# A change to a kernel

A Trainium2 kernel in raw Bass. Each change is traced through the code before it is run; then its result is given, and at the end why.

## The inputs

From the reference program:

~~~python
kernel_name = 'mk_gnn_ffn_d2_gnn_r64_b6c7a0'
~~~

The reference program's inputs, by name, type and shape:

~~~text
x: float32 [20000, 256]
src: int32 [10000]
dst: int32 [10000]
edge_attr_16: float32 [10000, 16]
edge_attr_4: float32 [10000, 4]
L0_gnn_W: float32 [4, 256, 64]
L0_gnn_a_src: float32 [4, 64]
L0_gnn_a_dst: float32 [4, 64]
L0_ffn_gate_w: float32 [256, 8]
L0_ffn_gate_b: float32 [8]
L0_ffn_w1: float32 [8, 256, 1024]
L0_ffn_b1: float32 [8, 1024]
L0_ffn_w2: float32 [8, 1024, 256]
L0_ffn_b2: float32 [8, 256]
L1_gnn_W_up0: float32 [64, 64]
L1_gnn_W_up1: float32 [64, 64]
L1_gnn_M1: float32 [16, 64]
L1_gnn_M2: float32 [64, 64]
L1_gnn_M3: float32 [64, 64]
L1_gnn_M4: float32 [64, 256]
L1_gnn_W_lin0: float32 [64, 64]
L1_gnn_W_lin1: float32 [64, 64]
L1_gnn_Wsc0: float32 [64, 64]
L1_gnn_Wsc1: float32 [64, 64]
L1_gnn_Wc0: float32 [64, 5]
L1_gnn_Wc1: float32 [64, 4]
L1_gnn_WB0: float32 [64, 64]
L1_gnn_WB1: float32 [64, 64]
L1_gnn_gamma0: float32 [64]
L1_gnn_beta0: float32 [64]
L1_gnn_gamma1: float32 [64]
L1_ffn_attention_mask: float32 [8, 1, 1, 64]
L1_ffn_wr: float32 [256, 1]
L1_ffn_br: float32 [1]
L1_ffn_w1: float32 [256, 1024]
L1_ffn_b1: float32 [1024]
L1_ffn_w2: float32 [1024, 256]
L1_ffn_b2: float32 [256]
~~~

## The kernel

This version passes the check below. Parts that the changes do not touch are left out, as marked.

~~~python
import itertools
from contextlib import ExitStack
import concourse.bass as bass
from concourse import mybir
F32 = mybir.dt.float32
BF16 = mybir.dt.bfloat16
I32 = mybir.dt.int32
U32 = mybir.dt.uint32
ALU = mybir.AluOpType
ACT = mybir.ActivationFunctionType
AX = mybir.AxisListType
P = 128
# ... lines 13 to 18 left out
NT = NG * G
# ... lines 20 to 25 left out
EXPERTS = 8
HID = 1024
CAP = 3125
FT = 5
# ... lines 30 to 38 left out
ROWS = 125
GN = 4
GC = GN * ROWS
SUPERS = (1, 1, 2, 4, 4, 4, 8, 8, 8)
GAT_IN = HEADS + C
class Tally:
    def __init__(self, sem, step=1):
        self.sem, self.step = sem, step
        self.base, self.i, self.per, self.n = 0, 0, 0, 0
    def add(self, k=1):
# ... lines 49 to 56 left out
def wait(eng, tally, less=0):
    v = tally.now(less)
    if not isinstance(v, int) or v > 0:
        eng.wait_ge(tally.sem, v)
def rounds(eng, n, body, *tallies, lead=1):
    for t in tallies:
        t.base, t.n, t.per = t.base + t.n, 0, 0
# ... lines 64 to 80 left out
        t.base, t.i, t.per, t.n = t.base + n * t.per, 0, 0, 0
class Banks:
    def __init__(self, banks, full, empty):
        self.banks, self.full, self.empty = banks, full, empty
# ... lines 85 to 98 left out
        bank = self.banks[t.n // t.step % len(self.banks)]
# ... lines 100 to 102 left out
class Stage:
# ... lines 104 to 113 left out
    def sb(self, name, shape, dt=F32):
        return self.ctx.enter_context(self.nc.sbuf_tensor(f"{self.tag}_{name}", shape, dt))
    def sem(self, name):
        self.used.append(self.nc.alloc_semaphore(name=f"{self.tag}_{name}"))
        return self.used[-1]
    def sems(self, name, n=2):
        return [self.sem(f"{name}{k}") for k in range(n)]
    def banks(self, name, first, n, psum):
        return Banks([psum[k] for k in range(first, first + n)], self.sem(f"{name}_full"), self.sem(f"{name}_empty"))
def hold(eng, passed):
    eng.sem_inc(passed, 1)
def ln_stats(dve, own, passed, rows, st, mv, tiles, ready):
    for j in range(tiles):
        last = dve.bn_stats(st[:, j, :], rows[:, j, :])
    last.then_inc(own.sem, 1)
    wait(dve, own.add())
    hold(dve, passed)
    for j in range(tiles):
        last = dve.bn_aggr(mv[:, j, :], st[:, j, :])
# ... lines 133 to 136 left out
def ln_apply(dve, own, deviation, rows, mv, sd, out, tiles, ready):
    wait(dve, deviation.add())
    dve.reciprocal(sd[:, :], sd[:, :]).then_inc(own.sem, 1)
    wait(dve, own.add())
    for j in range(tiles):
        last = dve.tensor_scalar(out[:, j, :], rows[:, j, :], mv[:, j, 0:1], sd[:, j:j + 1],
                                 ALU.subtract, ALU.mult)
# ... lines 144 to 152 left out
def stage_edges(nc, d, s, psum):
    NS, ND, NH, NR = 4, 6, 3, 3
# ... lines 155 to 159 left out
    tiles = lambda n: min(G, -(-E // P) - n * G)
    landed = lambda n, per: 16 * per * sum(tiles(i) for i in range(n % 4, n + 1, 4))
    with Stage(nc, "ge") as m:
# ... lines 163 to 169 left out
        same = [m.sb(f"same{b}", [P, G, P]) for b in range(2)]
        run = [m.sb(f"run{b}", [P, G, HEADS, EW]) for b in range(2)]
        agg = [m.sb(f"agg{b}", [P, G, C]) for b in range(LA)]
        row = [m.sb(f"row{b}", [P, GR], I32) for b in range(NR)]
# ... lines 174 to 181 left out
        st, mv, sd = m.sb("st", [P, 2, 2 * G, 6]), m.sb("mv", [P, 2, 2 * G, 2]), m.sb("sd", [P, 3, 2 * G])
# ... lines 183 to 185 left out
        more, back, ids32 = m.sb("more", [P, ET]), m.sb("back", [P, ET]), m.sb("ids32", [P, ET])
        tids, tlast, before = m.sb("tids", [T, 4], I32), m.sb("tlast", [T, T], I32), m.sb("before", [T, T])
# ... lines 188 to 190 left out
        first, last, joined = (m.sb(n, [T, HEADS, EW]) for n in ("first", "last", "joined"))
        best, wf, wt = m.sb("best", [T, HEADS]), m.sb("wf", [T, HEADS]), m.sb("wt", [T, HEADS, T])
        frec, fout = m.sb("frec", [T, HEADS]), m.sb("fout", [T, C])
        idx_in, c_in, w_in, copied = m.sem("idx_in"), m.sem("c_in"), m.sem("w_in"), m.sem("copied")
        zeroed, filled = m.sem("zeroed"), m.sem("filled")
        gathered, rows_in = m.sems("gathered", 4), m.sems("rows_in", NR)
        own, mean_full, w_ready, ends_ready = m.sem("own"), m.sem("mean_full"), m.sem("w_ready"), m.sem("ends_ready")
        xt_full, xt_empty, h_full, h_empty = m.sem("xt_full"), m.sem("xt_empty"), m.sem("h_full"), m.sem("h_empty")
        stats_ready, sd_ready, sc_ready, sc_turned = m.sem("stats_ready"), m.sem("sd_ready"), m.sem("sc_ready"), m.sem("sc_turned")
        shifted, exps, ex_turned, msg_ready = m.sem("shifted"), m.sem("exps"), m.sem("ex_turned"), m.sem("msg_ready")
        sum_full, sum_empty, agg_ready, agg_out = m.sem("sum_full"), m.sem("sum_empty"), m.sem("agg_ready"), m.sems("agg_out", 4)
        ends_out, tops_out = m.sems("ends_out"), m.sems("tops_out")
        joins_in, weighed, weigh_turned, wt_ready, joined_up, fout_ready, fout_out, xf_in = (
            m.sem(n) for n in ("joins_in", "weighed", "weigh_turned", "wt_ready", "joined_up", "fout_ready", "fout_out", "xf_in"))
        turned, hb, sb, scb, exb = psum[0:2], psum[2:4], psum[4:6], psum[6], psum[7]
# ... lines 206 to 210 left out
        with nc.Block() as block:
            @block.sync
            def _(sp):
# ... lines 214 to 221 left out
                def rows(n):
                    if n >= NR:
                        sp.wait_ge(msg_ready, n - NR + 1)
                    sp.dma_start(row[n % NR][:, :], d["dst_rows"][:, n * GR:(n + 1) * GR]).then_inc(rows_in[n % NR], 16)
# ... lines 226 to 246 left out
            def _(pool):
# ... lines 248 to 250 left out
                for n in range(EG + LAG):
                    if n < EG:
                        if n >= NS:
                            pool.wait_ge(xt_full, 4 * (n - NS + 1))
                            pool.wait_ge(stats_ready, n - NS + 1)
# ... lines 256 to 286 left out
            def _(dve):
                chain = Tally(own)
                def then(ins):
                    ins.then_inc(own, 1)
# ... lines 291 to 320 left out
                def stats(n):
# ... lines 322 to 327 left out
                    last_.then_inc(stats_ready, 1)
                def score(n):
                    r = sd[:, n % 3, :]
                    dve.wait_ge(sd_ready, n + 1)
# ... lines 332 to 346 left out
                def messages(n):
# ... lines 348 to 356 left out
                    dve.wait_ge(rows_in[n % NR], 16 * (n // NR + 1))
# ... lines 358 to 402 left out
            def _(act):
# ... lines 404 to 409 left out
                def turn(n):
                    for end, t in ((0, xts), (1, xtd)):
                        for k in range(2):
# ... lines 413 to 416 left out
                            act.activation(t[n % 2][:, k, :], turned[q % 2][:, :], ACT.Copy).then_inc(xt_empty, 1)
# ... lines 418 to 429 left out
                for n in range(EG + 3):
# ... lines 431 to 436 left out
                    if n < EG:
                        hidden(n, 0)
                        hidden(n, 1)
                        act.wait_ge(stats_ready, n + 1)
                        act.activation(sd[:, n % 3, :], mv[:, n % 2, :, 1], ACT.Sqrt, bias=s.eps[:, 0:1]).then_inc(sd_ready, 1)
# ... lines 442 to 453 left out
            def _(pe):
# ... lines 455 to 483 left out
                def turn_scores(n):
# ... lines 485 to 487 left out
                    pe.transpose(scb[0:4 * G, 0:P], sc[:, n % 2, :, :].rearrange("p j h -> p (j h)"), s.ident[:, :]).then_inc(sc_turned, 1)
                def turn_exps(n):
# ... lines 490 to 492 left out
                    pe.transpose(exb[:, 0:4 * G], ex[n % 2][:, :], s.ident[0:4 * G, 0:4 * G]).then_inc(ex_turned, 1)
# ... lines 494 to 519 left out
def stage_route(nc, d, s, psum):
    NB = 6
    R_IN = 16
    NS = 4
# ... lines 524 to 536 left out
    with Stage(nc, "rt") as m:
        rows = [m.sb(f"rows{b}", [P, G, C]) for b in range(NB)]
# ... lines 539 to 542 left out
        st, mv, sd = m.sb("st", [P, NT, 6]), m.sb("mv", [P, NT, 2]), m.sb("sd", [P, NT])
# ... lines 544 to 551 left out
        rank, base, gate_b = (m.sb(n, [P, EXPERTS]) for n in ("rank", "base", "gate_b"))
# ... lines 553 to 558 left out
        m_in, rbf_in, r_out, comp_in = m.sem("m_in"), m.sems("rbf_in"), m.sems("r_out", NS), m.sems("comp_in", NS)
        radial_full, radial_empty = m.sem("radial_full"), m.sem("radial_empty")
        scaled_ready = m.sem("scaled_ready")
        c_in, rows_in = m.sem("c_in"), m.sems("rows_in", NB)
        own, stats_done, aggr_done, sd_ready = m.sem("own"), m.sem("stats_done"), m.sem("aggr_done"), m.sem("sd_ready")
        mean_full, gc_ready, shifted, exps, hot_ready, counted, slots_ready = (
            m.sem(n) for n in ("mean_full", "gc_ready", "shifted", "exps", "hot_ready", "counted", "slots_ready"))
        sent = m.sems("sent")
        xt_full, xt_empty, lt_full, lt_empty, back_done, lg_empty = (
            m.sem(n) for n in ("xt_full", "xt_empty", "lt_full", "lt_empty", "back_done", "lg_empty"))
        turned, radial, flat, lgb, cnt = psum[0:3], psum[3], psum[4], psum[5:7], psum[7]
# ... lines 570 to 572 left out
        with nc.Block() as block:
            @block.sync
            def _(sp):
                def rows_in_of(g):
                    if g >= NB:
                        sp.wait_ge(xt_full, 2 * (g - NB + 1))
                        sp.wait_ge(stats_done, g - NB + 1)
                    sp.dma_start(rows[g % NB][:, :, :], group_rows(g)).then_inc(rows_in[g % NB], 16)
                def radial_in(u):
# ... lines 582 to 586 left out
                    for c in range(4):
                        sp.dma_start(comp[u % NS][c % 2 * H1:(c % 2 + 1) * H1, c // 2, :],
                                     d["sh_row"][c:c + 1, u * GR:(u + 1) * GR].to_broadcast([H1, GR])).then_inc(comp_in[u % NS], 16)
# ... lines 590 to 630 left out
            def _(dve):
                chain = Tally(own)
                def then(ins):
                    ins.then_inc(own, 1)
# ... lines 635 to 645 left out
                def stats(g):
                    dve.wait_ge(rows_in[g % NB], 16 * (g // NB + 1))
# ... lines 648 to 655 left out
                def logits(q):
                    t, z = columns(q), SUPERS[q] * G
                    dve.wait_ge(sd_ready, q + 1)
# ... lines 659 to 713 left out
            def _(act):
                def turn(g):
                    for k in range(2):
# ... lines 717 to 719 left out
                        act.activation(xt[g % 4][:, k, :], turned[(2 * g + k) % 3][:, :], ACT.Copy).then_inc(xt_empty, 1)
# ... lines 721 to 725 left out
                def radial_layer(u, k):
# ... lines 727 to 730 left out
                    act.activation(out[:, :], radial[0:P if k == 2 else H1, :], ACT.Silu).then_inc(radial_empty, 1)
                for n in range(NG + 9):
# ... lines 733 to 746 left out
                    if n in ends:
# ... lines 748 to 750 left out
                        act.activation(sd[:, t], mv[:, t, 1], ACT.Sqrt, bias=s.eps[:, 0:1]).then_inc(sd_ready, 1)
            @block.tensor
            def _(pe):
# ... lines 754 to 759 left out
                def turn(g):
                    pe.wait_ge(rows_in[g % NB], 16 * (g // NB + 1))
# ... lines 762 to 792 left out
                def radial_layer(u, k):
# ... lines 794 to 801 left out
                    pe.matmul(radial[0:P if k == 2 else H1, :], w[:, :], src[:, :], start=True, stop=True).then_inc(radial_full, 1)
# ... lines 803 to 818 left out
def stage_ffn(nc, d, s, psum, moe):
# ... lines 820 to 822 left out
    R = XB if moe else 4
# ... lines 824 to 828 left out
    with Stage(nc, tag) as m:
        tab = [m.sb(f"tab{r}", [P, FT, 2], I32) for r in range(R)] if moe else []
        rows = [m.sb(f"rows{r}", [P, FT, C]) for r in range(R)]
# ... lines 832 to 849 left out
        st, mv, sd = m.sb("st", [P, FT, 6]), m.sb("mv", [P, 2, FT, 2]), m.sb("sd", [P, 2, FT])
        safe = m.sb("safe", [P, FT, C]) if moe else None
        low = m.sb("low", [P, FT, C]) if moe else None
        tab_in, rows_in, scattered = m.sems("tab_in", R), m.sems("rows_in", R), m.sems("scattered", R)
        (w_in, zeroed, stats_ready, sd_ready, xn_ready, own, y_ready, w1_high, w2_high, w1_split, w2_split, x_split, h_split) = (
            m.sem(n) for n in ("w_in", "zeroed", "stats_ready", "sd_ready", "xn_ready", "own", "y_ready",
# ... lines 856 to 858 left out
        zeros_made, filled = m.sem("zeros_made"), m.sem("filled")
        turned = m.banks("turned", 0, 2, psum)
# ... lines 861 to 869 left out
        with nc.Block() as block:
# ... lines 871 to 900 left out
            def _(pool):
# ... lines 902 to 908 left out
                def gather(i, k):
# ... lines 910 to 916 left out
                    for j in range(FT):
                        for t, src in ((rows[r], d["X"] if moe else d["base"]),) + (() if moe else ((mk[r], d["factors"]),)):
                            pool.indirect_dma_start(
                                out=t[:, j, :], out_offset=None, in_=src,
                                in_offset=bass.IndirectOffsetOnAxis(ap=entry(i, k, j, 0), axis=0),
                                bounds_check=(NP if moe else N) - 1, oob_is_err=False).then_inc(rows_in[r], 16)
# ... lines 923 to 944 left out
            def _(act):
# ... lines 946 to 953 left out
                def body(i):
                    for k in range(M):
# ... lines 956 to 963 left out
                        for j in range(FT):
                            for t in range(2 * j, min(2 * j + 2, FT)):
# ... lines 966 to 968 left out
                                act.activation(x[0][:, :, n], bank, ACT.Copy).then_inc(turned.empty, 1)
# ... lines 970 to 999 left out
            def _(dve):
# ... lines 1001 to 1004 left out
                def then(ins):
                    ins.then_inc(own, 1)
# ... lines 1007 to 1030 left out
                def finish(k):
                    r, z = k % R, y[k % 2]
                    if moe:
# ... lines 1034 to 1038 left out
                        dve.tensor_scalar(low[:, :, :].bitcast(U32), z[:, :, :], 0.0, 0.0, ALU.mult, ALU.is_equal).then_inc(own, 1)
# ... lines 1040 to 1044 left out
                    dve.tensor_tensor(rows[r][:, :, :], rows[r][:, :, :], (safe if moe else z)[:, :, :], ALU.add).then_inc(y_ready, 1)
                FINISH = 4 if moe else 0
                def body(i):
                    for k in range(M):
# ... lines 1049 to 1058 left out
                        for j in range(FT):
                            if not at_start(i, k):
                                bias(i, k - 1, j)
                            if j == 1:
                                turn.add(FT)
                                dve.wait_ge(turned.empty, turn.now())
# ... lines 1065 to 1093 left out
            def _(pe):
# ... lines 1095 to 1116 left out
                def second(k, j):
                    bank = result.take(pe, tr)
                    js = slice(j * P, (j + 1) * P)
# ... lines 1120 to 1143 left out
H1 = 64
def planar(row):
    return row[:, H1:C].rearrange("p (c x) -> p x c", x=3)
def ln_apply_planar(dve, own, deviation, rows, mv, sd, out, tiles, ready):
    wait(dve, deviation.add())
    dve.reciprocal(sd[:, :], sd[:, :]).then_inc(own.sem, 1)
    wait(dve, own.add())
    for j in range(tiles):
        dve.tensor_scalar(out[:, j, 0:H1], rows[:, j, 0:H1], mv[:, j, 0:1], sd[:, j:j + 1], ALU.subtract, ALU.mult)
        last = dve.tensor_scalar(out[:, j, H1:C].rearrange("p (x c) -> p x c", x=3), planar(rows[:, j, :]),
                                 mv[:, j, 0:1], sd[:, j:j + 1], ALU.subtract, ALU.mult)
    last.then_inc(ready, 1)
def stage_messages(nc, d, s, psum):
    NB, ND, NR = 4, 4, 3
# ... lines 1158 to 1161 left out
    with Stage(nc, "ms") as m:
        rows = [m.sb(f"rows{b}", [P, G, C]) for b in range(NB)]
# ... lines 1164 to 1166 left out
        row = [m.sb(f"row{b}", [P, GR], I32) for b in range(NR)]
        same = [m.sb(f"same{b}", [P, G, P]) for b in range(2)]
        xt, sums = m.sb("xt", [P, 2, GR]), m.sb("sums", [P, 2, GR])
# ... lines 1170 to 1179 left out
        st, mv, sd, off = m.sb("st", [P, 2, G, 6]), m.sb("mv", [P, 4, G, 2]), m.sb("sd", [P, 4, G]), m.sb("off", [P, 4, G])
        tids, tfirst, later, part_t = m.sb("tids", [T, 4], I32), m.sb("tfirst", [T, T], I32), m.sb("later", [T, T]), m.sb("part_t", [T, T])
        tails = m.sb("tails", [T, C])
        w_in, idx_in, rows_in, row_in, rad_in = m.sem("w_in"), m.sem("idx_in"), m.sems("rows_in", NB), m.sems("row_in", NR), m.sems("rad_in", NR)
        own, stats_ready, sd_ready, rs_ready, xn_ready, m4_ready = (m.sem(n) for n in ("own", "stats_ready", "sd_ready", "rs_ready", "xn_ready", "m4_ready"))
        ring_full, ring_empty, tp_full, tp_used, msg_ready = (m.sem(n) for n in ("ring_full", "ring_empty", "tp_full", "tp_used", "msg_ready"))
        lin_full, sq_ready, v_full, u_ready, w_ready, bb_ready, joined = (m.sem(n) for n in ("lin_full", "sq_ready", "v_full", "u_ready", "w_ready", "bb_ready", "joined"))
# ... lines 1187 to 1208 left out
        with nc.Block() as block:
            @block.sync
            def _(sp):
# ... lines 1212 to 1217 left out
                for n in range(EG):
                    if n >= NR:
                        sp.wait_ge(msg_ready, n - NR + 1)
                    sp.dma_start(rad[n % NR][:, :, :].rearrange("p k e -> p (k e)"),
                                 flat[n * P * 2 * GR:(n + 1) * P * 2 * GR].rearrange("(p x) -> p x", p=P)).then_inc(rad_in[n % NR], 16)
                    sp.dma_start(row[n % NR][:, :], d["dst_rows"][:, n * GR:(n + 1) * GR]).then_inc(row_in[n % NR], 16)
            @block.gpsimd
            def _(pool):
# ... lines 1226 to 1234 left out
                for n in range(EG + LAG + 1):
                    if n < EG:
                        if n >= NB:
                            pool.wait_ge(xn_ready, n - NB + 1)
                        for j in range(G):
                            pool.indirect_dma_start(out=rows[n % NB][:, j, :], out_offset=None, in_=d["X"],
                                                    in_offset=bass.IndirectOffsetOnAxis(ap=src_col[:, n * G + j:n * G + j + 1], axis=0),
                                                    bounds_check=NP - 1, oob_is_err=False).then_inc(rows_in[n % NB], 16)
# ... lines 1243 to 1247 left out
            def _(act):
# ... lines 1249 to 1262 left out
                def turned(n):
# ... lines 1264 to 1285 left out
                def squares(n):
# ... lines 1287 to 1293 left out
                    act.activation(u1[:, 0:w], dup[:, 0:w], ACT.Identity, scale=kc[:, 5:6], bias=kc[:, 6:7]).then_inc(u_ready, 1)
                def weights(n):
# ... lines 1296 to 1298 left out
                    act.activation(w1[:, 0:w], vv[:, 0:w], ACT.Identity, scale=kc[:, 7:8], bias=kc[:, 8:9]).then_inc(w_ready, 1)
# ... lines 1300 to 1305 left out
                for n in range(-3, last_step):
# ... lines 1307 to 1320 left out
                    if 0 <= n + 3 < EG:
                        act.wait_ge(stats_ready, n + 4)
                        act.activation(sd[:, (n + 3) % 4, :], mv[:, (n + 3) % 4, :, 1], ACT.Sqrt, bias=s.eps[:, 0:1]).then_inc(sd_ready, 1)
# ... lines 1324 to 1328 left out
            def _(dve):
                chain = Tally(own)
                def then(ins):
                    ins.then_inc(own, 1)
                    wait(dve, chain.add())
                def set_up():
                    dve.wait_ge(w_in, 16 * 10)
                    dve.tensor_scalar(m4[:, 0, H1:2 * H1], m4[:, 0, H1:2 * H1], 3.0 ** -0.5, None, ALU.mult)
                    dve.tensor_scalar(m4[:, 1, 0:2 * H1], m4[:, 1, 0:2 * H1], 3.0 ** -0.5, None, ALU.mult).then_inc(m4_ready, 1)
                    then(dve.tensor_tensor(part_t[:, :], tfirst[:, :], tids[:, 2:3].to_broadcast([T, T]), ALU.is_equal))
                    then(dve.tensor_tensor(part_t[:, :], part_t[:, :], later[:, :], ALU.mult))
                def stats(n):
                    dve.wait_ge(rows_in[n % NB], 16 * G * (n // NB + 1))
# ... lines 1342 to 1346 left out
                    last_.then_inc(stats_ready, 1)
                def factors(n):
                    q = n % 4
                    dve.wait_ge(sd_ready, n + 1)
                    then(dve.reciprocal(sd[:, q, :], sd[:, q, :]))
                    dve.scalar_tensor_tensor(off[:, q, :], mv[:, q, :, 0], -1.0, sd[:, q, :], ALU.mult, ALU.mult).then_inc(rs_ready, 1)
                def messages(n, k):
# ... lines 1354 to 1364 left out
                    dve.tensor_tensor(z3[k][:, :, :, :], x3(u[:, :, H1:C]), one(tp[:, :, C:C + H1]), ALU.mult).then_inc(tp_used, 1)
# ... lines 1366 to 1371 left out
                def masks(n):
                    dve.wait_ge(row_in[n % NR], 16 * (n // NR + 1))
                    dve.tensor_tensor(same[n % 2][:, :, :], row[n % NR][:, :].rearrange("p (j e) -> p j e", e=P),
# ... lines 1375 to 1409 left out
            def _(pe):
# ... lines 1411 to 1421 left out
                def turn(n):
                    pe.wait_ge(xn_ready, n + 1)
                    for k in range(2):
                        bank = take(("turn", n, k))
                        for j in range(G):
                            last_ = pe.transpose(bank[:, j * P:(j + 1) * P], xn[n % 2][:, j, k * P:(k + 1) * P], s.ident[:, :])
                        last_.then_inc(ring_full, 1)
                def radial(n, k):
                    if k == 0:
                        pe.wait_ge(rad_in[n % NR], 16 * (n // NR + 1))
                    if 2 * n + k:
                        pe.wait_ge(tp_used, 2 * n + k)
                    for j in range(2):
                        halves = tp[:, j, :].rearrange("p (a b) -> p a b", a=2)
                        e = slice((2 * k + j) * P, (2 * k + j + 1) * P)
                        for r in range(2):
                            last_ = pe.matmul(halves[:, :, r * P:(r + 1) * P], rad[n % NR][:, r, e], m4[:, r, :].rearrange("p (a b) -> p a b", a=2), start=True, stop=True)
# ... lines 1439 to 1462 left out
                for n in range(-2, last_step):
# ... lines 1464 to 1472 left out
                    if n - 1 == EG:
                        pe.wait_ge(joined, 1)
                        bank = take(("tails", EG, 0))
                        for k in range(2):
                            last_ = pe.transpose(bank[0:T, k * P:(k + 1) * P], ends[:, k, :, 1], s.ident[:, :])
# ... lines 1478 to 1495 left out
def stage_node_sums(nc, d, s, psum):
    NR, ND, NX = 3, 3, 2
    with Stage(nc, "ns") as m:
        rows, dd = [m.sb(f"rows{b}", [P, GN, C]) for b in range(NR)], [m.sb(f"dd{b}", [P, GN, C]) for b in range(ND)]
# ... lines 1500 to 1502 left out
        st, mv = [m.sb(f"st{b}", [P, GN, 6]) for b in range(2)], [m.sb(f"mv{b}", [P, GN, 2]) for b in range(2)]
        sd, off = [m.sb(f"sd{b}", [P, GN]) for b in range(2)], [m.sb(f"off{b}", [P, GN]) for b in range(2)]
        w_in, rows_in, dd_in = m.sem("w_in"), m.sems("rows_in", NR), m.sems("dd_in", ND)
        own, stats_ready, sd_ready, factors_ready, scalars_ready, vectors_ready = (
            m.sem(n) for n in ("own", "stats_ready", "sd_ready", "factors_ready", "scalars_ready", "vectors_ready"))
        turned, xt_ready, summed, kept = (m.sem(n) for n in ("turned", "xt_ready", "summed", "kept"))
        x_bank = lambda n, k: psum[n % 2 * 2 + k]
        o_bank = lambda n, k: psum[4 + n % 2 * 2 + k]
        with nc.Block() as block:
            @block.sync
            def _(sp):
                for n in range(NG):
                    if n >= NR:
                        sp.wait_ge(scalars_ready, n - NR + 1)
                        sp.wait_ge(vectors_ready, n - NR + 1)
                    sp.dma_start(rows[n % NR][:, :, :], spans(d["X"], n)).then_inc(rows_in[n % NR], 16)
# ... lines 1519 to 1527 left out
            def _(dve):
                chain = Tally(own)
                def then(ins):
                    ins.then_inc(own, 1)
                    wait(dve, chain.add())
                def statistics(n):
                    b = n % 2
                    dve.wait_ge(rows_in[n % NR], 16 * (n // NR + 1))
                    for j in range(GN):
                        last = dve.bn_stats(st[b][0:ROWS, j, :], rows[n % NR][0:ROWS, j, :])
# ... lines 1538 to 1540 left out
                    for j in range(GN):
                        last = dve.bn_aggr(mv[b][0:ROWS, j, :], st[b][0:ROWS, j, :])
                    last.then_inc(stats_ready, 1)
                def scalars(n):
                    b = n % 2
                    dve.wait_ge(sd_ready, n + 1)
                    then(dve.reciprocal(sd[b][0:ROWS, :], sd[b][0:ROWS, :]))
                    dve.scalar_tensor_tensor(off[b][0:ROWS, :], mv[b][0:ROWS, :, 0], -1.0, sd[b][0:ROWS, :], ALU.mult, ALU.mult).then_inc(factors_ready, 1)
                    if n >= NX:
                        dve.wait_ge(turned, 2 * (n - NX + 1))
                    for j in range(GN):
                        last = dve.tensor_scalar(xn[n % NX][0:ROWS, j, 0:H1], rows[n % NR][0:ROWS, j, 0:H1], mv[b][0:ROWS, j, 0:1], sd[b][0:ROWS, j:j + 1],
                                                 ALU.subtract, ALU.mult)
                    last.then_inc(scalars_ready, 1)
                def batch_statistics(n):
                    dve.wait_ge(kept, 2 * (n + 1))
                    for k in range(2):
                        dve.bn_stats(s.ost[:, k, n, :], s.o[:, k, n * GC:(n + 1) * GC])
# ... lines 1559 to 1566 left out
            def _(act):
                def vectors(n):
                    b = n % 2
                    act.wait_ge(factors_ready, n + 1)
                    if n >= NX:
                        act.wait_ge(turned, 2 * (n - NX + 1))
                    for j in range(GN):
                        last = act.activation(xn[n % NX][0:ROWS, j, H1:C].rearrange("p (x c) -> p x c", x=3), planar(rows[n % NR][0:ROWS, j, :]), ACT.Identity,
                                              bias=off[b][0:ROWS, j:j + 1], scale=sd[b][0:ROWS, j:j + 1])
                    last.then_inc(vectors_ready, 1)
                for n in range(NG + 3):
                    if n < NG:
                        act.wait_ge(stats_ready, n + 1)
                        if n >= 2:
                            act.wait_ge(scalars_ready, n - 1)
                        act.activation(sd[n % 2][0:ROWS, :], mv[n % 2][0:ROWS, :, 1], ACT.Sqrt, bias=s.eps[0:ROWS, 0:1]).then_inc(sd_ready, 1)
                    if 0 <= n - 1 < NG:
                        vectors(n - 1)
                    if 0 <= n - 2 < NG:
# ... lines 1586 to 1588 left out
                        for k in range(2):
                            act.wait_ge(turned, 2 * q + k + 1)
# ... lines 1591 to 1597 left out
            def _(pe):
                def turn(n):
# ... lines 1600 to 1603 left out
                    for k in range(2):
                        for j in range(GN):
                            last = pe.transpose(x_bank(n, k)[:, j * ROWS:(j + 1) * ROWS], xn[n % NX][0:ROWS, j, k * P:(k + 1) * P], s.ident[0:ROWS, 0:ROWS])
                        last.then_inc(turned, 1)
                def sums(n):
# ... lines 1609 to 1611 left out
                    for k in range(2):
                        pe.wait_ge(xt_ready, 2 * n + k + 1)
                        pe.matmul(o_bank(n, k)[:, 0:GC], w_sc[:, k, :], xt[n % NX][:, k, :], start=True, stop=False)
                        for j in range(GN):
                            last = pe.matmul(o_bank(n, k)[:, j * ROWS:(j + 1) * ROWS], dd[n % ND][0:ROWS, j, k * P:(k + 1) * P], s.ident[0:ROWS, 0:ROWS],
# ... lines 1617 to 1624 left out
def stage_norm_factors(nc, d, s, psum):
    with Stage(nc, "nf") as m:
        mv, sq, gam, beta, sel = m.sb("mv", [P, 2, 2]), m.sb("sq", [P, 2]), m.sb("gam", [P, 2]), m.sb("beta", [P, 1]), m.sb("sel", [P, 2, P])
        val = m.sb("val", [P, 2])
        c_in, own, sq_ready, nrm, val_ready, sd = (m.sem(n) for n in ("c_in", "own", "sq_ready", "nrm", "val_ready", "sd"))
        with nc.Block() as block:
# ... lines 1631 to 1633 left out
                    sp.dma_start(t, d[name]).then_inc(c_in, 16)
            @block.vector
            def _(dve):
                chain = Tally(own)
                def then(ins):
                    ins.then_inc(own, 1)
                    wait(dve, chain.add())
                dve.wait_ge(c_in, 48)
                for k in range(2):
                    last = dve.bn_aggr(mv[:, k, :], s.ost[:, k, :, :].rearrange("p g n -> p (g n)"))
                then(last)
                then(dve.tensor_tensor(sq[:, :], mv[:, :, 0], mv[:, :, 0], ALU.mult))
                dve.tensor_tensor(sq[:, :], sq[:, :], mv[:, :, 1], ALU.add).then_inc(sq_ready, 1)
                dve.wait_ge(nrm, 1)
                then(dve.tensor_scalar(val[:, 0:1], psum[0][:, 0:1], 1.0 / 3.0, None, ALU.mult))
                then(dve.tensor_scalar(val[:, 1:2], psum[0][:, 0:1], 1.0 / 3.0, None, ALU.mult))
                dve.tensor_copy(val[0:H1, 0:1], mv[0:H1, 0, 1:2]).then_inc(val_ready, 1)
                dve.wait_ge(sd, 1)
                then(dve.reciprocal(val[:, :], val[:, :]))
                then(dve.tensor_tensor(s.factor[:, :], val[:, :], gam[:, :], ALU.mult))
                then(dve.memset(s.shift[:, :], 0.0))
                then(dve.tensor_tensor(sq[0:H1, 0:1], mv[0:H1, 0, 0:1], s.factor[0:H1, 0:1], ALU.mult))
                then(dve.tensor_tensor(s.shift[0:H1, 0:1], beta[0:H1, :], sq[0:H1, 0:1], ALU.subtract))
            @block.scalar
            def _(act):
                act.wait_ge(val_ready, 1)
                act.activation(val[:, :], val[:, :], ACT.Sqrt, bias=s.eps[:, 0:1]).then_inc(sd, 1)
            @block.tensor
            def _(pe):
                pe.wait_ge(c_in, 48)
                pe.wait_ge(sq_ready, 1)
                pe.matmul(psum[0][:, 0:1], sel[:, 0, :], sq[:, 0:1], start=True, stop=False)
                pe.matmul(psum[0][:, 0:1], sel[:, 1, :], sq[:, 1:2], start=False, stop=True).then_inc(nrm, 1)
def stage_node_update(nc, d, s, psum):
    NR, NB = 4, 3
    with Stage(nc, "nu") as m:
        rows, base = [m.sb(f"rows{b}", [P, GN, C]) for b in range(NR)], [m.sb(f"base{b}", [P, GN, C]) for b in range(NB)]
        nt = [m.sb(f"nt{b}", [P, 2, GC]) for b in range(2)]
        wr, total, mean = m.sb("wr", [P, C]), m.sb("total", [P, 1]), m.sb("mean", [P, 1])
        junk = [m.sb(f"junk{b}", [P, C]) for b in range(4)]
        st = [m.sb(f"st{b}", [P, GN, 6]) for b in range(2)]
# ... lines 1675 to 1682 stand in the diff
            return s.banks[0:ROWS, n % DEPTH * 2 + j // 2, o:o + C]
        with nc.Block() as block:
            @block.sync
# ... lines 1686 to 1692 stand in the diff
            @block.gpsimd
            def _(pool):
                for b in range(NB):
                    pool.memset(base[b][:, :, :], 0.0).then_inc(cleared, 1)
                for n in range(NG):
                    pool.wait_ge(base_ready, n + 1)
                    pool.dma_start(spans(d["out"], n), base[n % NB][:, :, :]).then_inc(base_out[n % NB], 16)
                for b in range(NB):
                    pool.wait_ge(base_out[b], 16 * len(range(b, NG, NB)))
            @block.scalar
            def _(act):
                act.wait_ge(cleared, NB)
# ... lines 1705 to 1711 stand in the diff
                        last.then_inc(nt_ready, 1)
                    if 0 <= n - 1 < NG:
                        q = n - 1
                        act.wait_ge(stats_ready, q + 1)
                        if q >= 2:
                            act.wait_ge(factors_ready, q - 1)
                        act.activation(sd[q % 2][0:ROWS, :], s.mv[0:ROWS, q * GN:(q + 1) * GN, 1], ACT.Sqrt, bias=s.eps[0:ROWS, 0:1]).then_inc(sd_ready, 1)
                    if 0 <= n - 2:
                        q = n - 2
                        act.wait_ge(factors_ready, q + 1)
# ... lines 1722 to 1746 stand in the diff
                def then(ins):
# ... lines 1748 to 1756 stand in the diff
                    last.then_inc(stats_ready, 1)
# ... lines 1758 to 1764 stand in the diff
                    dve.wait_ge(sd_ready, n + 1)
                    if n >= 2:
                        dve.wait_ge(base_ready, n - 1)
                    then(dve.reciprocal(s.rs[0:ROWS, t], sd[b][0:ROWS, :]))
                    dve.tensor_scalar(grow[b][0:ROWS, :], s.rs[0:ROWS, t], 1.0, None, ALU.add)
                    dve.scalar_tensor_tensor(off[b][0:ROWS, :], s.mv[0:ROWS, t, 0], -1.0, s.rs[0:ROWS, t], ALU.mult, ALU.mult).then_inc(factors_ready, 1)
                then(dve.memset(s.weight[:, :], 0.0))
                dve.wait_ge(w_in, 16)
                then(dve.tensor_reduce(total[:, :], wr[:, :], AX.X, ALU.add))
                then(dve.tensor_scalar(mean[:, :], total[:, :], 1.0 / C, None, ALU.mult))
                then(dve.tensor_scalar(wr[:, :], wr[:, :], mean[:, 0:1], None, ALU.subtract))
                for n in range(NG + 1):
                    if n < NG:
                        statistics(n)
                    if n >= 1:
                        factors(n - 1)
                    if n < NG:
                        dots(n)
                dve.wait_ge(dots_ready, NG)
                then(dve.tensor_tensor(s.weight[0:ROWS, :], s.weight[0:ROWS, :], s.rs[0:ROWS, :], ALU.mult))
def stage_select(nc, d, s, psum):
    with Stage(nc, "se") as m:
        w, v, gt, eq, pos = (m.sb(n, [P, NT]) for n in ("w", "v", "gt", "eq", "pos"))
        above, mk = m.sb("above", [P, 1]), m.sb("mk", [P, NT, 2])
        junk = m.sb("junk", [P, 3, NT])
        real, ones_row, tri32 = m.sb("real", [P, NT]), m.sb("ones_row", [P, NT]), m.sb("tri32", [P, P])
        ones32 = m.sb("ones32", [P, P])
        STEPS = 16
        bits = m.sb("bits", [P, 3 * STEPS], I32)
        best, cand, step = m.sb("best", [P, 1], I32), m.sb("cand", [P, 3], I32), m.sb("step", [P, 1], I32)
        ok, enough, cnt = m.sb("ok", [P, 3]), m.sb("enough", [P, 1]), m.sb("cnt", [P, 3])
        br, neg, sign, want, thr, room = (m.sb(n, [P, 1]) for n in ("br", "neg", "sign", "want", "thr", "room"))
        slot, places = m.sb("slot", [P, NT], I32), m.sb("places", [P, 2, NT], I32)
        column, row = m.sb("column", [P, NT]), m.sb("row", [P, NT])
        count, node, node32 = m.sb("count", [P, P]), m.sb("node", [P, NT]), m.sb("node32", [P, NT], I32)
        spare = m.sb("spare", [P, MT])
        in_column = [m.sb(f"in_column{b}", [P, TB, P]) for b in range(2)]
        in_row = [m.sb(f"in_row{b}", [P, TB, MT]) for b in range(2)]
        value = [m.sb(f"value{b}", [P, TB, 2, MT]) for b in range(2)]
        made, used, gathered_up = m.sem("made"), m.sem("used"), m.sem("gathered_up")
        raw1, raw2 = m.sb("raw1", [P, 2, HID]), m.sb("raw2", [P, HID // P, C])
        weights_in, high = m.sem("weights_in"), m.sem("high")
        absent = m.sb("absent", [P, NT])
        mk_ready, mk_out, c_in, own, cnt_ready, total_ready, h_ready, counted = (m.sem(n) for n in ("mk_ready", "mk_out", "c_in", "own", "cnt_ready", "total_ready", "h_ready", "counted"))
        with nc.Block() as block:
# ... lines 1810 to 1826 left out
            def _(dve):
                chain, totals, counts = Tally(own), Tally(total_ready), Tally(cnt_ready)
                def then(ins):
                    ins.then_inc(own, 1)
# ... lines 1831 to 1835 left out
                then(dve.tensor_scalar(v[0:ROWS, :], s.rs[0:ROWS, :], 1.0, None, ALU.add))
                then(dve.reciprocal(v[0:ROWS, :], v[0:ROWS, :]))
                dve.tensor_copy(mk[0:ROWS, :, 0], s.mv[0:ROWS, :, 0])
                dve.tensor_tensor(mk[0:ROWS, :, 1], v[0:ROWS, :], s.rs[0:ROWS, :], ALU.mult).then_inc(mk_ready, 1)
                dve.wait_ge(c_in, 16 * 7)
                dve.tensor_copy(node[:, :], node32[:, :])
                then(dve.tensor_scalar(w[:, :], s.weight[:, :], br[:, 0:1], None, ALU.add))
                then(dve.tensor_scalar(junk[:, 0, :], w[:, :], 0.0, None, ALU.is_ge))
                then(dve.tensor_tensor(junk[:, 0, :], junk[:, 0, :], real[:, :], ALU.mult))
                dve.tensor_reduce(cnt[:, 0:1], junk[:, 0, :], AX.X, ALU.add).then_inc(cnt_ready, 1)
# ... lines 1846 to 1853 left out
                for i in range(STEPS):
                    ways, low = (1, 30) if i == 0 else (3, 30 - 2 * i)
                    then(dve.tensor_tensor(cand[:, 0:ways], best[:, 0:1].to_broadcast([P, ways]), bits[:, 3 * i:3 * i + ways], ALU.bitwise_or))
                    for c in range(ways):
                        last = dve.tensor_scalar(junk[:, c, :], v[:, :], cand[:, c:c + 1].bitcast(F32), None, ALU.is_ge, ALU.add, accum_out=cnt[:, c:c + 1])
                    last.then_inc(cnt_ready, 1)
                    wait(dve, totals.add())
                    then(dve.tensor_scalar(ok[:, 0:ways], psum[0][:, 0:ways], want[:, 0:1], None, ALU.is_ge, ALU.add, accum_out=enough[:, :]))
# ... lines 1862 to 1924 left out
def stages(nc, d, s, psum):
# ... lines 1926 to 1929 left out
    with ExitStack() as kept:
        sb = lambda name, shape, dt=F32: kept.enter_context(nc.sbuf_tensor(name, shape, dt))
        s.weight, s.rs, s.mv = sb("weight", [P, NT]), sb("rs", [P, NT]), sb("mv", [P, NT, 2])
        d["factors"] = d["XN"].rearrange("n c -> (n c)")[0:NP * 2].rearrange("(n w) -> n w", w=2)
        with nc.sbuf_tensor("o", [P, 2, ROWS * NT], F32) as s.o, nc.sbuf_tensor("ost", [P, 2, NG, 6], F32) as s.ost, \
# ... lines 1935 to 1943 left out
        d["base"] = d["out"]
        stage_ffn(nc, d, s, psum, False)
def _layout_rest(np, v, a, f, pad, col, halves):
# ... lines 1947 to 1952 left out
    ids, at = [], 0
# ... lines 1954 to 1968 left out
    def blocks(w0, w1):
        z = np.zeros((P, 2, P), np.float32)
        w0, w1 = f(w0), f(w1)
        z[:H1, 0, :H1], z[H1:, 0, H1:], z[:H1, 1, :H1], z[H1:, 1, H1:] = w0, w1, w1, w1
# ... lines 1973 to 1977 left out
    a["wc"] = np.broadcast_to(np.concatenate([f(v["L1_gnn_Wc0"]).T, f(v["L1_gnn_Wc1"]).T])[None], (P, 9, H1))
    a["M3_twice"] = np.concatenate([f(v["L1_gnn_M3"])] * 2, 1)
    m4 = f(v["L1_gnn_M4"]).reshape(H1, 4, H1)
    pairs = np.zeros((2, H1, 2, 4, H1), np.float32)
    for comp, (r, q) in enumerate(((0, 0), (0, 1), (1, 0), (1, 1))):
        for part, at in (((0, 0), (2, 2)) if comp == 0 else ((3, q), (1, 2 + q))):
# ... lines 1984 to 1986 left out
    a["w_dup"] = np.concatenate([np.concatenate([w0, w0], 1), np.zeros((H1, P), np.float32)])
    c, e = f(v["L1_gnn_Wc0"]), f(v["L1_gnn_Wc1"])
    two = lambda x, y: np.concatenate([x, y])
    a["kc"] = np.stack([two(c[:, 3], e[:, 2]), two(c[:, 1], e[:, 1]), two(c[:, 4], e[:, 3]), two(c[:, 0], e[:, 0]),
                        two(c[:, 2], np.zeros(H1, np.float32))] + [two(e[:, j], e[:, j]) for j in (2, 1, 3, 0)], 1)
# ... lines 1992 to 1996 left out
    a["beta"] = np.concatenate([f(v["L1_gnn_beta0"]), np.zeros(H1, np.float32)])[:, None]
    p, q = np.arange(P)[:, None], np.arange(P)[None]
    same = (p % H1 == q % H1)
    a["same_channel"] = np.stack([same & (p >= H1), same], 1).astype(np.float32)
    a["wr"] = spread(v["L1_ffn_wr"])
# ... lines 2002 to 2004 left out
    first, last = dst[::P], dst[P - 1::P]
# ... lines 2006 to 2023 left out
def build(nc, d):
    s = Kept()
    with ExitStack() as ctx:
        def sb(name, shape, dt=F32):
            return ctx.enter_context(nc.sbuf_tensor(name, shape, dt))
        s.banks = ctx.enter_context(nc.psum_tensor("bank", [P, 8, 512], F32))
        psum = [s.banks[:, k, :] for k in range(8)]
        s.ident = sb("ident", [P, P])
# ... lines 2032 to 2040 left out
def _layout(np, v):
# ... lines 2042 to 2048 left out
    both = np.stack([src.reshape(EG, G, P), dst.reshape(EG, G, P)], 1)
# ... lines 2050 to 2054 left out
    a["ident"] = np.eye(P, dtype=np.float32)
# ... lines 2056 to 2061 left out
SCRATCH = {"X": (NP, C), "XN": (NP, C), "H": (EP, C), "D": (NP, C), "R": (H1, EP)}
# ... lines 2063 to 2081 left out
~~~

## The check

Each version is built for the chip and then run in the instruction-level simulator with its race detector on. The run must end, and the outputs must be finite and agree with the reference within bounds. A version can fail by a data race, a semaphore race, a deadlock, NaN or inf, wrong values, a read of memory that it has not written, or a refusal by the build. The simulator fills memory that was never written with NaN and refuses most reads of bytes that still belong to an earlier tile.

## Change 1, to the kernel above

~~~diff
--- before.py
+++ after.py
@@ -1675,8 +1675,8 @@
         sd, grow, off = ([m.sb(f"{n}{b}", [P, GN]) for b in range(2)] for n in ("sd", "grow", "off"))
         cleared = m.sem("cleared")
         w_in, rows_in, base_out = m.sem("w_in"), m.sems("rows_in", NR), m.sems("base_out", NB)
-        own, added, stats_ready, sd_ready, factors_ready, dots_ready, base_ready, nt_ready = (
-            m.sem(n) for n in ("own", "added", "stats_ready", "sd_ready", "factors_ready", "dots_ready", "base_ready", "nt_ready"))
+        own, turned, added, stats_ready, sd_ready, factors_ready, dots_ready, base_ready, nt_ready = (
+            m.sem(n) for n in ("own", "turned", "added", "stats_ready", "sd_ready", "factors_ready", "dots_ready", "base_ready", "nt_ready"))
         DEPTH = 4
         def sum_at(n, j):
             o = j % 2 * C
@@ -1686,7 +1686,8 @@
             def _(sp):
                 for n in range(NG):
                     if n >= NR:
-                        sp.wait_ge(added, n - NR + 1)
+                        sp.wait_ge(base_ready, n - NR + 1)
+                        sp.wait_ge(dots_ready, n - NR + 1)
                     sp.dma_start(rows[n % NR][:, :, :], spans(d["X"], n)).then_inc(rows_in[n % NR], 16)
                     if n == 0:
                         sp.dma_start(wr[:, :], d["wr"]).then_inc(w_in, 16)
@@ -1705,7 +1706,7 @@
                 for n in range(NG + 2):
                     if n < NG:
                         if n >= 2:
-                            act.wait_ge(added, n - 1)
+                            act.wait_ge(turned, n - 1)
                         for k in range(2):
                             last = act.activation(nt[n % 2][:, k, :], s.o[:, k, n * GC:(n + 1) * GC], ACT.Identity,
                                                   bias=s.shift[:, k:k + 1], scale=s.factor[:, k:k + 1])
@@ -1722,25 +1723,22 @@
                         if q >= NB:
                             act.wait_ge(base_out[q % NB], 16 * (q // NB))
                         for j in range(GN):
-                            last = act.activation(base[q % NB][0:ROWS, j, :], sum_at(q, j), ACT.Identity,
+                            last = act.activation(base[q % NB][0:ROWS, j, :], rows[q % NR][0:ROWS, j, :], ACT.Identity,
                                                   bias=off[q % 2][0:ROWS, j:j + 1], scale=grow[q % 2][0:ROWS, j:j + 1])
                         last.then_inc(base_ready, 1)
             @block.tensor
             def _(pe):
                 for n in range(NG):
-                    pe.wait_ge(rows_in[n % NR], 16 * (n // NR + 1))
                     if n >= DEPTH:
-                        pe.wait_ge(base_ready, n - DEPTH + 1)
-                        pe.wait_ge(dots_ready, n - DEPTH + 1)
+                        pe.wait_ge(added, n - DEPTH + 1)
                     pe.wait_ge(nt_ready, n + 1)
                     for j in range(GN):
                         out, js = sum_at(n, j), slice(j * ROWS, (j + 1) * ROWS)
                         vec = planar(out)
-                        pe.matmul(out, s.ident[0:ROWS, 0:ROWS], rows[n % NR][0:ROWS, j, :], start=True, stop=False)
-                        pe.matmul(out[:, 0:H1], nt[n % 2][:, 0, js], s.ident[:, 0:H1], start=False, stop=False)
-                        pe.matmul(vec[:, 0, :], nt[n % 2][:, 0, js], s.ident[:, H1:P], start=False, stop=False)
-                        last = pe.matmul(vec[:, 1:3, :], nt[n % 2][:, 1, js], s.ident[:, :].rearrange("p (x c) -> p x c", x=2), start=False, stop=True)
-                    last.then_inc(added, 1)
+                        pe.matmul(out[:, 0:H1], nt[n % 2][:, 0, js], s.ident[:, 0:H1], start=True, stop=True)
+                        pe.matmul(vec[:, 0, :], nt[n % 2][:, 0, js], s.ident[:, H1:P], start=True, stop=True)
+                        last = pe.transpose(vec[:, 1:3, :], nt[n % 2][:, 1, js], s.ident[:, :])
+                    last.then_inc(turned, 1)
             @block.vector
             def _(dve):
                 chain = Tally(own)
@@ -1748,9 +1746,13 @@
                     ins.then_inc(own, 1)
                     wait(dve, chain.add())
                 def statistics(n):
+                    dve.wait_ge(rows_in[n % NR], 16 * (n // NR + 1))
+                    dve.wait_ge(turned, n + 1)
+                    b, r = n % DEPTH * 2, rows[n % NR][0:ROWS, :, :].rearrange("p (k j) c -> p k (j c)", k=2)
+                    dve.tensor_tensor(r, r, s.banks[0:ROWS, b:b + 2, :], ALU.add).then_inc(added, 1)
                     dve.wait_ge(added, n + 1)
                     for j in range(GN):
-                        last = dve.bn_stats(st[n % 2][0:ROWS, j, :], sum_at(n, j))
+                        last = dve.bn_stats(st[n % 2][0:ROWS, j, :], rows[n % NR][0:ROWS, j, :])
                     then(last)
                     for j in range(GN):
                         last = dve.bn_aggr(s.mv[0:ROWS, n * GN + j, :], st[n % 2][0:ROWS, j, :])
@@ -1758,7 +1760,7 @@
                 def dots(n):
                     for j in range(GN):
                         t = n * GN + j
-                        last = dve.scalar_tensor_tensor(junk[j][0:ROWS, :], sum_at(n, j), 1.0, wr[0:ROWS, :], ALU.mult, ALU.mult, accum_out=s.weight[0:ROWS, t:t + 1])
+                        last = dve.scalar_tensor_tensor(junk[j][0:ROWS, :], rows[n % NR][0:ROWS, j, :], 1.0, wr[0:ROWS, :], ALU.mult, ALU.mult, accum_out=s.weight[0:ROWS, t:t + 1])
                     last.then_inc(dots_ready, 1)
                 def factors(n):
                     b, t = n % 2, slice(n * GN, (n + 1) * GN)
~~~

### Trace

1. Inventory of the diff.
 - Semaphores: `turned` is added beside `added`.
 - SP: the refill of `rows[n % NR]` waits on `base_ready` and `dots_ready`, not on `added`.
 - ACT: reuse of `nt[n % 2]` waits on `turned`; the output activation reads `rows[q % NR]`, not `sum_at(q, j)`.
 - PE: the `rows_in` wait and the identity matmul over `rows` go; the bank wait becomes `added`; the three remaining products are separate groups, the last a `pe.transpose`; the increment goes to `turned`.
 - DVE: `statistics` waits on `rows_in` and `turned`, adds two banks into `rows` in place, increments `added` and waits on it; `bn_stats` and `dots` read `rows`.

2. Shapes. `planar` takes columns 64 to C in threes of H1=64, so C is 256, and four rows of 256 fill two banks of 512 fp32. `rows[n % NR][0:ROWS, :, :].rearrange("p (k j) c -> p k (j c)", k=2)` is [125, 2, 512], and `s.banks[0:ROWS, b:b + 2, :]` is [125, 2, 512]. Row j sits at k=j//2, offset (j%2)*256; `sum_at` gives bank `n % DEPTH * 2 + j // 2`, offset `j % 2 * C`. The two layouts agree, and b = 0, 2, 4, 6 stays inside eight banks.

3. Is every PSUM column written before the add? For j=0, `out[:, 0:H1]` covers 0..63. `vec[:, 0, :]` covers 64, 67, ..., 253. `vec[:, 1:3, :]` covers the residues one and two of the same triples. That is 64 + 64 + 128 = 256 columns on 125 partitions, so no unwritten column reaches the add.

4. Do the repeated `start=True` flags damage earlier columns? The Trainium skill's page on PSUM says that `first_mm` clears the bits of the whole bank over the written quadrants, not the data. No product here accumulates on another: each column gets exactly one write. The clears for j=1 in bank b leave the values of j=0 in place. The old sum is replaced by the DVE add, so nothing relies on a set bit.

5. The transpose. The input `nt[n % 2][:, 1, js]` is [128, 125] fp32, the identity [128, 128], the result [125, 128], written to an output view [125, 2, 64]. The element order is x-major, the same order as the old `rearrange("p (x c) -> p x c", x=2)` on the moving side, so column x*64+c lands at 64 + 3c + 1 + x. The pairing quirk in the skill concerns 1- and 2-byte elements; this one is fp32 into an fp32 bank. Could the builder demand that the output be two-dimensional? Printed transposes all have 2-D outputs, and the skill does not say. Nothing printed closes this; it remains an open risk, not a finding.

6. Operands of the add. `dve.tensor_tensor(r, r, s.banks[...], ALU.add)` has one PSUM input, the number the skill allows, one SBUF input and an SBUF output identical to it, both fp32. A PSUM operand rules out two-port mode, so the exact in-place overlap is element by element. All operands start at partition 0.

7. PE against DVE on banks. n=0: PE fills banks 0,1 and increments `turned` to 1 on its last instruction; matmuls complete in program order. DVE passes `dve.wait_ge(turned, n + 1)` at 1 and reads 0,1. n=1..3 use banks 2..7. n=4 returns to banks 0,1 behind `pe.wait_ge(added, n - DEPTH + 1)` = 1, which is the completion of the add for n=0. For n=9 the value is 6, the add for n=5, also banks 2,3. Since no other reader of these banks remains (ACT, `bn_stats` and `dots` all moved), `added` covers the only one. No collision either.

8. DVE read after its own write. The add increments `added`, then `dve.wait_ge(added, n + 1)` precedes `bn_stats`. The skill warns that the drain alone does not make such a read safe; here the wait does. `dots(n)` follows the same wait in program order. Only the add increments `added`, so neither waiter can be satisfied by another source.

9. Who supplies `rows` to the add? `dve.wait_ge(rows_in[n % NR], 16 * (n // NR + 1))`: n=0 asks 16, n=4 asks 32 on slot 0. Each slot has its own semaphore and one load in flight, since load n+4 waits for later consumers. PE no longer touches `rows`, so its dropped wait loses nothing.

10. Refill of `rows`. Load n=4 into slot 0 waits `base_ready` ≥ 1 and `dots_ready` ≥ 1. Readers and writers of slot 0 for n=0 are the add, `bn_stats`, `dots` and the ACT output pass. The first two are awaited on DVE before `dots(0)` ends; the increments sit on the last `dots` and last ACT instruction of strict-FIFO engines. At n=NG-1 the values are NG-4 for both, the same tile distance.

11. ACT reading `rows[q % NR]`. It waits `factors_ready` ≥ q+1, which is incremented by DVE in `factors(q)`, after DVE itself waited for the add of q. So the in-place write is complete. DVE `dots(q)` only reads `rows` as well, and these two reads do not conflict.

12. `nt` reuse. At n=2 ACT waits `turned` ≥ 1: PE finished reading `nt[0]` for n=0. At n=3, 2, `nt[1]`. The new value needs the same distance as the old one.

13. Cycles. DVE runs statistics(n), factors(n-1), dots(n). Statistics(4) needs load 4, hence base(0) and dots(0). ACT makes base(0) in its trip 2, after sd(1), needing stats(1), and `factors_ready` ≥ 1, from DVE trip 1. ACT trip 2 needs `turned` ≥ 1. PE n=4 needs add(0). Factors(2) in DVE trip 3 waits `base_ready` ≥ 1, produced in ACT trip 2. Statistics(3) needs nt(3), where ACT trip 3 opens with `turned` ≥ 2. All arrows point backward. Tail: factors(NG-1) needs sd(NG-1) from ACT trip NG and base(NG-3) from trip NG-1; both come without further DVE work.

14. Values. The sum rows + transposed `nt` is the same as the old accumulation apart from rounding; statistics, dots and output all take it from `rows`. The copy in `d["X"]` is not altered.

15. Weighing. No ordering gap, missing write or stale value appears. The riskiest new access is the in-place add over `rows` seen by ACT; it is closed by `act.wait_ge(factors_ready, q + 1)` together with the DVE wait on `added`. The remaining doubt is builder acceptance of the three-dimensional transpose output. The forecast is a pass.

Verdict before the run: it passes the check (chance of passing: 88 in 100).

### Result

The version passed the check. It also gave the right result on a Trainium2 chip.

## Why change 1 passed

A near version failed with a data race:

~~~text
PsumBankConflict: PSUM bank conflict (core 0): PE WRITE(bank) and the earlier PE WRITE(bank) both use PSUM bank 0, partitions 0-31, and nothing orders them: the earlier instruction is PE instruction #12084 and engine PE is only synchronized with PE instructions through #12083. PSUM collision: two Tensor Engine matmuls from different row tiles (stationary operands at SBUF partitions 0 and 64, tiling mode 64x128) write the same PSUM bank quadrant (partitions 0-124 and 0-124) without ordering. The PE array runs different row tiles of one tiling mode concurrently; on trn2 this is NRT error 1004 (PSUM_COLLISION) at 4 or more fp32 columns per matmul and silently wrong sums at 1-2 columns.
[cut]
~~~

From that version to this one:

~~~diff
--- before.py
+++ after.py
@@ -1736,6 +1736,6 @@
                         out, js = sum_at(n, j), slice(j * ROWS, (j + 1) * ROWS)
                         vec = planar(out)
-                        pe.transpose(out[:, 0:H1], nt[n % 2][0:H1, 0, js], s.ident[0:H1, 0:H1])
-                        pe.transpose(vec[:, 0, :], nt[n % 2][H1:P, 0, js], s.ident[H1:P, H1:P])
+                        pe.matmul(out[:, 0:H1], nt[n % 2][:, 0, js], s.ident[:, 0:H1], start=True, stop=True)
+                        pe.matmul(vec[:, 0, :], nt[n % 2][:, 0, js], s.ident[:, H1:P], start=True, stop=True)
                         last = pe.transpose(vec[:, 1:3, :], nt[n % 2][:, 1, js], s.ident[:, :])
                     last.then_inc(turned, 1)
~~~

The likeliest place to break is the set of PE writes into one PSUM bank. For each j the loop writes `out[:, 0:H1]`, `vec[:, 0, :]` and `vec[:, 1:3, :]`, all in the same bank on partitions 0-124, with no wait between them.

In the near version the first two were `pe.transpose` over `nt[n % 2][0:H1, 0, js]` and `nt[n % 2][H1:P, 0, js]`. Those stationary operands start at SBUF partitions 0 and 64, so they are two row tiles of mode 64x128. The message names exactly that pair of tiles in bank 0. In this loop only those two lines have stationary operands of 64 partitions, and they are the only lines that the repair changes. The rule comes from the message, and the skill page on PSUM says the same: different row tiles may not access one bank at the same time.

This version reads all 128 partitions: `pe.matmul(out[:, 0:H1], nt[n % 2][:, 0, js], s.ident[:, 0:H1], start=True, stop=True)` and its twin with `s.ident[:, H1:P]`. Both use the full row range, as does the closing transpose, so no two row tiles exist. The identity column slices choose the 64 channels, and the other rows add zero. Each column is written once, so the bits cleared by `start=True` do not matter. `pe.wait_ge(added, n - DEPTH + 1)` guards reuse of the banks.

The trace in hindsight. The forecast was right. Steps 3, 4 and 7 carry the pass for PSUM: 64 + 64 + 128 = 256 columns each written once, and for n=9 the wait value 9 - 4 + 1 = 6 is the add for n=5 on banks 2 and 3. Steps 8, 10 and 11 close the accesses to `rows`.

The trace never asked whether the three PE writes into one bank use different row tiles; step 7 treats only PE against DVE. The line that removes that risk, the full `nt[n % 2][:, 0, js]`, was therefore not named.

The result settles the doubt of step 5: the build accepts the transpose output `vec[:, 1:3, :]`, and its values are right in the simulator and on the chip.

To carry over. When PE products into one PSUM bank are recast, compare the start partition and height of every stationary operand: slices of one tiling mode that start at partitions 0 and 64 become separate row tiles, which need ordering where they write the same bank quadrant, while full 128-partition operands do not.
